# A change to a kernel

A Trainium2 kernel in Tile for eight cores. Each change is traced through the code before it is run; then its result is given, and at the end why.

## The inputs

From the reference program:

~~~python
kernel_name = 'mk_seq_preln_d1_jaxref_r4_5cbb7b'
_drawn_inputs = setup_float32
def setup_float32(seed: int=0):
    np.random.seed(seed)
    _w = jnp.asarray
    def _L0_attn_setup():
        import jax, jax.numpy as jnp
        import numpy as np
        B, S, E = (2, 1024, 256)
        H = 16
        W = 64
        def _chunk3(x):
            prev = jnp.pad(x[:, :-1], ((0, 0), (1, 0), (0, 0), (0, 0), (0, 0)))
            nxt = jnp.pad(x[:, 1:], ((0, 0), (0, 1), (0, 0), (0, 0), (0, 0)))
            return jnp.stack([prev, x, nxt], axis=-1)
        key = jax.random.key(0)
        ks = jax.random.split(key, 4)
        hs = jax.random.normal(ks[0], (B, S, E), jnp.float32)
        def lin(k):
            kw, kb = jax.random.split(k)
            return (jax.random.normal(kw, (E, E), jnp.float32) * 0.02, jax.random.normal(kb, (E,), jnp.float32) * 0.02)
        Wq, bq = lin(ks[1])
        Wk, bk = lin(ks[2])
        Wv, bv = lin(ks[3])
        return {'hidden_states': hs, 'Wq': Wq, 'bq': bq, 'Wk': Wk, 'bk': bk, 'Wv': Wv, 'bv': bv}
    _L0_attn_in = _L0_attn_setup()
    def _L0_ffn_setup():
        import jax, jax.numpy as jnp
        import numpy as np
        D = 256
        H = 1024
        E = 8
        TOPK = 2
        CAP_F = 1.25
        key = jax.random.key(0)
        ks = jax.random.split(key, 6)
        sc = 0.02
        return {'x': jax.random.normal(ks[0], (4, 512, D), jnp.float32), 'Wg': jax.random.normal(ks[1], (D, E), jnp.float32) * sc, 'bg': jnp.zeros((E,), jnp.float32), 'W1': jax.random.normal(ks[2], (E, D, H), jnp.float32) * sc, 'W2': jax.random.normal(ks[3], (E, D, H), jnp.float32) * sc, 'W3': jax.random.normal(ks[4], (E, H, D), jnp.float32) * sc}
    _L0_ffn_in = _L0_ffn_setup()
    _d = {'L0_attn_hidden_states': _L0_attn_in['hidden_states'], 'L0_attn_Wq': _L0_attn_in['Wq'], 'L0_attn_bq': _L0_attn_in['bq'], 'L0_attn_Wk': _L0_attn_in['Wk'], 'L0_attn_bk': _L0_attn_in['bk'], 'L0_attn_Wv': _L0_attn_in['Wv'], 'L0_attn_bv': _L0_attn_in['bv'], 'L0_ffn_Wg': _L0_ffn_in['Wg'], 'L0_ffn_bg': _L0_ffn_in['bg'], 'L0_ffn_W1': _L0_ffn_in['W1'], 'L0_ffn_W2': _L0_ffn_in['W2'], 'L0_ffn_W3': _L0_ffn_in['W3']}
    _x0 = _d['L0_attn_hidden_states']
    _d['L0_attn_hidden_states'] = jax.random.normal(jax.random.fold_in(jax.random.key(0), 1), (32, 512, 256), dtype=_x0.dtype)
    del _x0
    return _d
def setup_float32(seed=0):
    import zlib
    import numpy as np
    out = dict(_drawn_inputs(seed))
    spreads = {'L0_ffn_bg': (0.0, 0.749)}
    factors = {'L0_attn_Wq': 8.0,
     'L0_attn_bq': 8.0,
     'L0_attn_Wk': 8.0,
     'L0_attn_bk': 200.0,
     'L0_attn_bv': 2.787,
     'L0_ffn_Wg': 3.457,
     'L0_ffn_W1': 3.033,
     'L0_ffn_W2': 3.0,
     'L0_ffn_W3': 2.999}
    for name, (base, spread) in spreads.items():
        noise = np.random.default_rng([zlib.crc32(name.encode()), seed]).standard_normal(out[name].shape)
        drawn = base * np.exp(spread * noise) if base else spread * noise
        out[name] = jnp.asarray(drawn.astype(out[name].dtype))
    for name, factor in factors.items():
        out[name] = (out[name] * factor).astype(out[name].dtype)
    return out
def setup_inputs():
    return {k: jnp.asarray(v).astype(jnp.bfloat16) for k, v in setup_float32(0).items()}
~~~

## The kernel

This version passes the check below. Parts that the changes do not touch are left out, as marked.

~~~python
import concourse.bass as bass
import concourse.tile as tile
from concourse import mybir
from concourse.libnrt import PhysicalAddress, logical_to_physical_core_id
from concourse.masks import make_identity
from concourse.replica_groups import get_dma_mask_from_physical
from concourse.kernels.custom_comms.mesh import (
    tile_mesh_alltoall_device,
)
BF = mybir.dt.bfloat16
F16 = mybir.dt.float16
F32 = mybir.dt.float32
I32 = mybir.dt.int32
U32 = mybir.dt.uint32
ALU = mybir.AluOpType
ACTF = mybir.ActivationFunctionType
AX = mybir.AxisListType
NSTEP = 4
NE = 8
CAP = 2560
EPS = 1e-5
SLOTS = 384
VS = 2048
RW = 294
BIG = 65536.0
DEN_LO = 1e-20
DEN_HI = 1e30
GROUPS = [list(range(8))]
def input_shard_spec():
    return {}
def bc(ap, shape):
    return ap.to_broadcast(shape)
class K:
    def __init__(self, tc, ins, outs):
        self.tc = tc
        self.nc = tc.nc
        self.ins = ins
        self.out = outs[0]
    def consts(self, pool, psum):
        nc, ins = self.nc, self.ins
        self.ident = pool.tile([128, 128], F16, name="ident")
        make_identity(nc, self.ident[:])
        identb = pool.tile([128, 128], BF, name="identb")
        make_identity(nc, identb[:])
        ones = pool.tile([128, 128], F16, name="ones")
        nc.vector.memset(ones[:], 1.0)
        self.ones = ones
        def mask(name, pattern, base, cm, op):
            m = pool.tile([128, 128], F16, name=name)
            nc.gpsimd.affine_select(m[:], ones[:], pattern, op, 0.0, base=base, channel_multiplier=cm)
            return m
# ... lines 52 to 54 left out
        le16b = pool.tile([128, 128], F16, name="le16b")
# ... lines 56 to 60 left out
        self.m_eq = pool.tile([128, 128], F16, name="m_eq")
        nc.vector.tensor_copy(self.m_eq[:], tri_strict[:])
        self.m_all0 = pool.tile([128, 128], F16, name="m_all0")
        p0 = pool.tile([128, 1], F32, name="p0")
        self.p0 = p0
        pi = pool.tile([128, 1], I32, name="pi")
        nc.gpsimd.iota(pi[:], [[0, 1]], base=0, channel_multiplier=1)
        pb = pool.tile([128, 1], I32, name="pb")
# ... lines 69 to 71 left out
        self.m_pre = pool.tile([128, 128], F16, name="m_pre")
        nc.vector.tensor_scalar(self.m_pre[:], lt16[:], p0[:], None, ALU.mult)
        po = pool.tile([128, 1], I32, name="po")
        nc.vector.tensor_single_scalar(po[:], pi[:], 16, ALU.bitwise_and)
        modd = pool.tile([128, 1], F32, name="modd")
        nc.vector.tensor_single_scalar(modd[:], po[:], 0.0, ALU.not_equal)
        meven = pool.tile([128, 1], F32, name="meven")
        nc.vector.tensor_single_scalar(meven[:], po[:], 0.0, ALU.is_equal)
        self.modd, self.meven = modd, meven
        io = pool.tile([128, 4, 8], I32, name="io")
        nc.gpsimd.iota(io[:], [[0, 4], [1, 8]], base=0, channel_multiplier=0)
        self.iota8 = pool.tile([128, 4, 8], F32, name="iota8")
        nc.vector.tensor_copy(self.iota8[:], io[:])
        self.eoff = pool.tile([128, 4, 8], F32, name="eoff")
        nc.vector.tensor_single_scalar(self.eoff[:], self.iota8[:], float(VS), ALU.mult)
        i128 = pool.tile([128, 128], I32, name="i128")
        nc.gpsimd.iota(i128[:], [[1, 128]], base=0, channel_multiplier=0)
        self.iota128 = pool.tile([128, 128], F16, name="iota128")
        nc.vector.tensor_copy(self.iota128[:], i128[:])
        ih = pool.tile([128, 8, 3], I32, name="ih")
        nc.gpsimd.iota(ih[:], [[16, 8], [1, 3]], base=0, channel_multiplier=0)
        self.hlist = pool.tile([128, 24], F16, name="hlist")
        nc.vector.tensor_copy(self.hlist[:], ih[:].rearrange("p a b -> p (a b)"))
        ni = pool.tile([128, 16], I32, name="ni")
        nc.gpsimd.iota(ni[:], [[512, 4], [16, 4]], base=0, channel_multiplier=1)
        p48 = pool.tile([128, 1], I32, name="p48")
        nc.vector.tensor_single_scalar(p48[:], pi[:], 4, ALU.arith_shift_right)
        p48f = pool.tile([128, 1], F32, name="p48f")
        nc.vector.tensor_single_scalar(p48f[:], p48[:], 48.0, ALU.mult)
        self.nidx = pool.tile([128, 16], F32, name="nidx")
        nc.vector.tensor_scalar(self.nidx[:], ni[:], p48f[:], None, ALU.add)
        self.trash = pool.tile([128, 1], F32, name="trash")
        nc.vector.tensor_single_scalar(self.trash[:], pi[:], 2048.0, ALU.add)
        self.mhalf = pool.tile([128, 4], F32, name="mhalf")
        nc.gpsimd.memset(self.mhalf[:], -0.5)
        cnt = pool.tile([128, 2], I32, name="cnt")
        nc.gpsimd.iota(cnt[:, 0:1], [[0, 1]], base=0, channel_multiplier=1)
        nc.gpsimd.iota(cnt[:, 1:2], [[0, 1]], base=127, channel_multiplier=-1)
        cf = pool.tile([128, 2], F32, name="cf")
        nc.vector.tensor_copy(cf[:], cnt[:])
        ge1 = pool.tile([128, 2], F32, name="ge1")
        nc.vector.tensor_single_scalar(ge1[:], cf[:], 63.5, ALU.is_lt)
        z1 = pool.tile([128, 2], F32, name="z1")
# ... lines 115 to 117 left out
        self.npad = cf
        wT = []
        for i, nm in enumerate(["Wq", "Wk", "Wv"]):
            w = pool.tile([128, 2, 256], BF, name="wld", bufs=2)
            nc.scalar.dma_start(w[:], ins["L0_attn_" + nm][:, :].rearrange("(t p) d -> p t d", p=128))
            ps = psum.tile([128, 2, 256], BF, name="tp", tag="tp")
# ... lines 124 to 128 left out
            o = pool.tile([128, 2, 256], BF, name="wT" + nm)
# ... lines 130 to 134 left out
        self.WqT, self.WkT, self.WvT = wT
        bq16 = pool.tile([128, 2], BF, name="bq16")
# ... lines 137 to 139 left out
        self.bq = pool.tile([128, 2], F32, name="bq")
        nc.vector.tensor_single_scalar(self.bq[:], bq16[:], 0.25, ALU.mult)
        bk16 = pool.tile([128, 2], BF, name="bk16")
# ... lines 143 to 145 left out
        bk32 = pool.tile([128, 2], F32, name="bk32")
        nc.vector.tensor_single_scalar(bk32[:], bk16[:], -1.0, ALU.mult)
        hm = pool.tile([128, 8], F32, name="hm")
        nc.gpsimd.memset(hm[:], 1.0)
        hm2 = pool.tile([128, 8], F32, name="hm2")
        nc.gpsimd.affine_select(hm2[:], hm[:], [[-16, 8]], ALU.is_ge, 0.0, base=0, channel_multiplier=1)
        hm3 = pool.tile([128, 8], F32, name="hm3")
        nc.gpsimd.affine_select(hm3[:], hm2[:], [[16, 8]], ALU.is_ge, 0.0, base=15, channel_multiplier=-1)
        self.BKn = pool.tile([128, 2, 8], F16, name="BKn")
        for g in range(2):
            nc.vector.tensor_scalar(self.BKn[:, g, :], hm3[:], bk32[:, g:g + 1], None, ALU.mult)
        self.bv = pool.tile([128, 256], BF, name="bv")
        nc.scalar.dma_start(self.bv[:], ins["L0_attn_bv"][:].unsqueeze(0).to_broadcast([128, 256]))
        self.bg = pool.tile([128, 8], BF, name="bg")
        nc.scalar.dma_start(self.bg[:], ins["L0_ffn_bg"][:].unsqueeze(0).to_broadcast([128, 8]))
        self.Wg = pool.tile([128, 2, 8], BF, name="Wg")
        nc.scalar.dma_start(self.Wg[:], ins["L0_ffn_Wg"][:, :].rearrange("(k p) e -> p k e", p=128))
    def load_weights(self, pool):
        nc, ins = self.nc, self.ins
        self.W1, self.W2, self.W3 = [], [], []
        for e in range(NE):
            w1 = pool.tile([128, 2, 1024], BF, name=f"W1_{e}")
            nc.sync.dma_start(w1[:], ins["L0_ffn_W1"][e].rearrange("(k p) h -> p k h", p=128))
            w2 = pool.tile([128, 2, 1024], BF, name=f"W2_{e}")
            nc.sync.dma_start(w2[:], ins["L0_ffn_W2"][e].rearrange("(k p) h -> p k h", p=128))
            w3 = pool.tile([128, 8, 256], BF, name=f"W3_{e}")
            nc.sync.dma_start(w3[:], ins["L0_ffn_W3"][e].rearrange("(k p) d -> p k d", p=128))
            self.W1.append(w1)
            self.W2.append(w2)
            self.W3.append(w3)
    def rstd(self, pool, mv, tag):
        nc = self.nc
        ve = pool.tile([128, 4], F32, name="ve", tag=tag + "ve")
        nc.vector.tensor_single_scalar(ve[:], mv[:, :, 1], EPS, ALU.add)
        r = pool.tile([128, 4], F32, name="rs", tag=tag + "rs")
        nc.gpsimd.tensor_tensor(r[:], ve[:], self.mhalf[:], ALU.pow)
        nb = pool.tile([128, 4], F32, name="nb", tag=tag + "nb")
        nc.vector.scalar_tensor_tensor(nb[:], mv[:, :, 0], -1.0, r[:], ALU.mult, ALU.mult)
        return ve, r, nb
    def load_x(self, j):
        nc = self.nc
        x = self.ins["L0_attn_hidden_states"]
        xt = self.apool.tile([128, 4, 256], BF, name=f"xt{j}", bufs=1)
        nc.sync.dma_start(
            xt[:], x[bass.ds(self.pid + 8 * j, 1), :, :].rearrange("b (t p) d -> p (b t) d", p=128)
        )
        self.xt.append(xt)
    def front(self, j):
        nc, pool = self.nc, self.apool
        xt = self.xt[j]
        st = pool.tile([128, 4, 6], F32, name="st")
        mv = pool.tile([128, 4, 2], F32, name="mv")
        for t in range(4):
            nc.vector.bn_stats(st[:, t, :], xt[:, t, :])
            nc.vector.bn_aggr(mv[:, t, :], st[:, t, :])
        _, rs, nb = self.rstd(pool, mv, "a")
        xh = pool.tile([128, 4, 256], F16, name="xh", bufs=1)
        for t in range(4):
            nc.gpsimd.tensor_scalar(
                xh[:, t, :], xt[:, t, :], rs[:, t:t + 1], nb[:, t:t + 1], ALU.mult, ALU.add
            )
        yield
        xT = pool.tile([128, 2, 576], F16, name="xT", bufs=1)
        self.transpose_tiles(xh, xT)
        nc.vector.tensor_copy(xT[:, :, 512:576], xT[:, :, 0:64])
        yield
        QT = pool.tile([128, 2, 512], F16, name="QT")
        Kr = pool.tile([128, 2, 512], F16, name="Kr", bufs=1)
        Kb = pool.tile([128, 2, 8, 2, 64], F16, name="Kb")
        for g in range(2):
            for dst, W in ((QT, self.WqT), (Kr, self.WkT)):
                ps = self.pp.tile([128, 512], F32, name="pj", tag="pj")
                for k in range(2):
                    nc.tensor.matmul(
                        ps[:], W[:, k, g * 128:(g + 1) * 128], xT[:, k, 0:512], start=(k == 0), stop=(k == 1)
                    )
                if dst is QT:
                    nc.vector.tensor_scalar(QT[:, g, :], ps[:], self.bq[:, g:g + 1], None, ALU.add)
                else:
                    nc.scalar.copy(Kr[:, g, :], ps[:])
                    for par, m in ((0, self.meven), (1, self.modd)):
                        nc.vector.tensor_scalar(
                            Kb[:, g, :, par, :], Kr[:, g, :].rearrange("p (c i) -> p c i", i=64), m[:], None, ALU.mult
                        )
            yield
        Vb = self.Vb[j % 2]
        for w in range(4):
            sh = w // 2
            ps = self.pp.tile([128, 2, 256], F32, name="pj", tag="pj")
            for ci in range(2):
                c = 4 * (w % 2) + 2 * ci + sh
                for k in range(2):
                    nc.tensor.matmul(
                        ps[:, ci, :], xT[:, k, c * 64:c * 64 + 128], self.WvT[:, k, :], start=(k == 0), stop=(k == 1)
                    )
            for par in range(2):
                lo = par * 64
                c = 4 * (w % 2) + sh + par
                src = ps[lo:lo + 64, :, :].rearrange("p c (r q d) -> p c r q d", q=2, d=16)[:, :, :, par, :]
                bvs = self.bv[lo:lo + 64, :].rearrange("p (r q d) -> p r q d", q=2, d=16)[:, :, par, :]
                if c < 6:
                    nc.vector.tensor_tensor(
                        Vb[lo:lo + 64, c:c + 3:2, :, par * 17:par * 17 + 16],
                        src,
                        bvs.unsqueeze(1).to_broadcast([64, 2, 8, 16]),
                        ALU.add,
                    )
                else:
                    for ci in range(2):
                        nc.vector.tensor_tensor(
                            Vb[lo:lo + 64, (c + 2 * ci) % 8, :, par * 17:par * 17 + 16], src[:, ci], bvs, ALU.add
                        )
            if w % 2 == 1:
                yield
        pad = self.pad[j % 2]
        for mi, m in ((0, 0), (1, 3)):
            ps = self.pp.tile([128, 16], F32, name="pj", tag="pj")
            for g in range(2):
                nc.tensor.matmul(
                    ps[:, g * 8:(g + 1) * 8], QT[:, g, m * 128:(m + 1) * 128], self.BKn[:, g, :], start=True, stop=True
                )
            nc.scalar.activation(pad[:, m, :], ps[:], ACTF.Exp)
            nc.vector.tensor_scalar(pad[:, m, :], pad[:, m, :], self.npad[:, mi:mi + 1], None, ALU.mult)
        self.fr.append((xt, QT, Kb, Vb, pad))
        yield
    def scores(self, j, g, k):
        nc = self.nc
        xt, QT, Kb, Vb, pad = self.fr[j]
        P = self.P[g]
        lo = 128 if k == 0 else 64
        hi = 384 if k == 3 else 448
        tiles = [self.psS.tile([128, 2, 512], F32, name=f"S{h}", tag=f"S{h}") for h in range(2)]
        for h in range(2):
            for ci in range(2):
                c = 2 * k + ci
                q0 = max(0, c - 1) * 64
                q1 = min(8, c + 2) * 64
                base = 64 if ci == 0 else 256
                if c == 0:
                    base = 128
                for r in (2 * h, 2 * h + 1):
                    nc.tensor.matmul(
                        tiles[h][:, r % 2, base:base + (q1 - q0)],
                        Kb[r * 32:(r + 1) * 32, g, c, :, :],
                        QT[r * 32:(r + 1) * 32, g, q0:q1],
                        start=True,
                        stop=True,
                    )
            nc.scalar.activation(P[:, 2 * h:2 * h + 2, k, lo:hi], tiles[h][:, :, lo:hi], ACTF.Exp)
    def pv(self, j, g, m):
        nc, pool = self.nc, self.apool
        xt, QT, Kb, Vb, pad = self.fr[j]
        P = self.P[g]
        if g == 0 and m == 0:
            self.at.append(pool.tile([128, 4, 256], F32, name="at"))
            self.dn.append(pool.tile([128, 64], F32, name="dn"))
        po = self.po.tile([128, 136], F32, name="po", tag="po")
        for r in range(4):
            srcs = [(P[:, r, m, 128:256], 2 * m), (P[:, r, m, 256:384], 2 * m + 1)]
            if m > 0:
                srcs.append((P[:, r, m - 1, 384:512], 2 * m - 1))
            if m < 3:
                srcs.append((P[:, r, m + 1, 0:128], 2 * m + 2))
            for i, (l, c) in enumerate(srcs):
                nc.tensor.matmul(
                    po[:, r * 34:(r + 1) * 34], l, Vb[:, c, g * 4 + r, :], start=(i == 0), stop=(i == len(srcs) - 1)
                )
        self.evac = (j, g, m, po)
    def finish_pv(self):
        if self.evac is None:
            return
        nc, pool = self.nc, self.apool
        j, g, m, po = self.evac
        self.evac = None
        at, dn, pad = self.at[j], self.dn[j], self.fr[j][4]
        pov = po[:].rearrange("p (h d) -> p h d", d=17)
        den = dn[:, (m * 2 + g) * 8:(m * 2 + g + 1) * 8]
        nc.vector.tensor_tensor(den, pov[:, :, 16], pad[:, m, g * 8:(g + 1) * 8], ALU.add)
        rec = pool.tile([128, 8], F32, name="rec")
        nc.vector.reciprocal(rec[:], den)
        nc.vector.tensor_tensor(
            at[:, m, g * 128:(g + 1) * 128].rearrange("p (h d) -> p h d", d=16),
            pov[:, :, 0:16],
            rec[:].unsqueeze(2).to_broadcast([128, 8, 16]),
            ALU.mult,
        )
    def attention(self):
        E = mybir.EngineType
        for _ in self.front(0):
            pass
        self.load_weights(self.wts)
        self.evac = None
        with self.tc.manual_schedule(engines={E.PE, E.Activation, E.DVE, E.Pool}):
            posts, nxt, i = [], iter(()), 0
            while i < 8 * NSTEP + 4 or posts:
                self.finish_pv()
                if i < 8 * NSTEP:
                    j, r = divmod(i, 8)
                    if r == 0:
                        nxt = self.front(j + 1) if j + 1 < NSTEP else iter(())
                    self.scores(j, r // 4, r % 4)
                if i % 8 == 1 and 8 < i < 8 * NSTEP + 4:
                    posts.append(self.post(i // 8 - 1))
                posts = [p for p in posts if next(p, 0) is None]
                next(nxt, None)
                if 4 <= i < 8 * NSTEP + 4:
                    j, r = divmod(i - 4, 8)
                    self.pv(j, r // 4, r % 4)
                i += 1
    def transpose_tiles(self, src, dst):
        nc = self.nc
        ps = self.pp.tile([128, 2, 512], F16, name="tp", tag="pj")
        for t in range(4):
            for k in range(2):
                nc.tensor.transpose(
                    ps[:, k, t * 128:(t + 1) * 128], src[:, t, k * 128:(k + 1) * 128], self.ident[:]
                )
        nc.vector.tensor_copy(dst[:, :, 0:512], ps[:])
    def post(self, j):
        nc, pool = self.nc, self.apool
        xt, x1, dn = self.xt[j], self.at[j], self.dn[j]
        st = pool.tile([128, 4, 6], F32, name="st2")
        mv = pool.tile([128, 4, 2], F32, name="mv2")
        for t in range(5):
            if t > 0:
                nc.vector.bn_stats(st[:, t - 1, :], x1[:, t - 1, :])
                nc.vector.bn_aggr(mv[:, t - 1, :], st[:, t - 1, :])
            if t < 4:
                nc.gpsimd.tensor_tensor(x1[:, t, :], x1[:, t, :], xt[:, t, :], ALU.add)
                yield
        ve, rs, nb = self.rstd(pool, mv, "b")
        snd = pool.tile([128, 4, RW], F16, name="snd")
        for t in range(4):
            nc.gpsimd.tensor_scalar(
                snd[:, t, 0:256], x1[:, t, :], rs[:, t:t + 1], nb[:, t:t + 1], ALU.mult, ALU.add
            )
        nc.vector.tensor_mul(mv[:, :, 1], ve[:], rs[:])
        nc.vector.tensor_copy(snd[:, :, 290:292], mv[:])
        nc.vector.tensor_sub(snd[:, :, 292:294], mv[:], snd[:, :, 290:292])
        gd = pool.tile([128, 2, 64], F32, name="gd")
        bad = pool.tile([128, 1], F32, name="bad")
        nc.vector.tensor_single_scalar(gd[:, 0, :], dn[:], DEN_LO, ALU.is_ge)
        nc.vector.scalar_tensor_tensor(gd[:, 1, :], dn[:], DEN_HI, gd[:, 0, :], ALU.is_le, ALU.mult)
        nc.vector.tensor_reduce(bad[:], gd[:, 1, :], AX.X, ALU.min)
        nc.vector.tensor_scalar(
            snd[:, :, 264:265], bad[:].unsqueeze(1).to_broadcast([128, 4, 1]), -1.0, 1.0, ALU.mult, ALU.add
        )
        yield
        yield
        xT = pool.tile([128, 2, 512], F16, name="x2T", bufs=1)
        self.transpose_tiles(snd, xT)
        yield
        pg = self.rt.tile([128, 4, 8], F32, name="pg", tag="rt")
        for t in range(4):
            for k in range(2):
                nc.tensor.matmul(
                    pg[:, t, :], xT[:, k, t * 128:(t + 1) * 128], self.Wg[:, k, :], start=(k == 0), stop=(k == 1)
                )
        lg = pool.tile([128, 4, 8], F32, name="lg")
        nc.vector.tensor_tensor(lg[:], pg[:], self.bg[:].unsqueeze(1).to_broadcast([128, 4, 8]), ALU.add)
        mx = pool.tile([128, 4, 8], F32, name="mx")
        mi = pool.tile([128, 4, 8], U32, name="mi")
        for t in range(4):
            nc.vector.max(mx[:, t, :], lg[:, t, :])
            nc.vector.max_index(mi[:, t, :], mx[:, t, :], lg[:, t, :])
        mf = pool.tile([128, 4, 2], F32, name="mf")
        nc.vector.tensor_copy(mf[:], mi[:, :, 0:2])
        dv = pool.tile([128, 4], F32, name="dv")
        nc.vector.tensor_sub(dv[:], mx[:, :, 1], mx[:, :, 0])
        th = pool.tile([128, 4], F32, name="th")
        nc.scalar.activation(th[:], dv[:], ACTF.Tanh, scale=0.5)
        yield
        w1 = pool.tile([128, 4], F32, name="w1")
        nc.vector.tensor_scalar(w1[:], th[:], -0.5, 0.5, ALU.mult, ALU.add)
        w2 = pool.tile([128, 4], F32, name="w2")
        nc.vector.tensor_scalar(w2[:], th[:], 0.5, 0.5, ALU.mult, ALU.add)
        S = [128, 4, 8]
        o1 = pool.tile(S, F32, name="o1")
        o2 = pool.tile(S, F32, name="o2")
        nc.vector.tensor_tensor(o1[:], self.iota8[:], mf[:, :, 0:1].to_broadcast(S), ALU.is_equal)
        nc.vector.tensor_tensor(o2[:], self.iota8[:], mf[:, :, 1:2].to_broadcast(S), ALU.is_equal)
        nc.vector.tensor_add(snd[:, :, 256:264], o1[:], o2[:])
        nc.vector.tensor_tensor(o1[:], o1[:], w1[:].unsqueeze(2).to_broadcast(S), ALU.mult)
        nc.vector.tensor_tensor(o2[:], o2[:], w2[:].unsqueeze(2).to_broadcast(S), ALU.mult)
        nc.vector.tensor_add(snd[:, :, 265:273], o1[:], o2[:])
        pc = self.rt.tile([128, 4, 8], F32, name="pc", tag="rt")
        pt = self.po.tile([128, 9], F32, name="ptot", tag="po")
        for t in range(4):
            for u in range(t + 1):
                nc.tensor.matmul(
                    pc[:, t, :],
                    (self.tri_incl if u == t else self.ones)[:],
                    snd[:, u, 256:264],
                    start=(u == 0),
                    stop=(u == t),
                )
        for u in range(4):
            nc.tensor.matmul(pt[:], self.ones[:], snd[:, u, 256:265], start=(u == 0), stop=(u == 3))
        nc.vector.tensor_copy(snd[:, :, 273:281], pc[:])
        nc.vector.tensor_copy(snd[:, :, 281:290], pt[:].unsqueeze(1).to_broadcast([128, 4, 9]))
        yield
        rcv = self.apool.tile([128, 4, RW], F16, name="rcv")
        tile_mesh_alltoall_device(
            self.tc, rcv[:], snd[:], "R (S p) t f -> S (R p) t f", replica_groups=GROUPS
        )
        yield
        yield
        S = [128, 4, 8]
        lab = rcv[:, :, 256:264]
        pr = self.rt.tile([128, 7, 9], F32, name="pr", tag="rt")
        for t in range(4):
            for u in range(4):
                m = self.m_le if u < t else (self.m_eq if u == t else self.m_lt)
                nc.tensor.matmul(pr[:, t, 0:8], m[:], rcv[:, u, 256:264], start=(u == 0), stop=(u == 3))
        for u in range(4):
            nc.tensor.matmul(pr[:, 4, 0:8], self.ones[:], rcv[:, u, 256:264], start=(u == 0), stop=(u == 3))
        nc.tensor.matmul(pr[:, 5, :], self.m_pre[:], rcv[:, 0, 281:290], start=True, stop=True)
        nc.tensor.matmul(pr[:, 6, :], self.m_all0[:], rcv[:, 0, 281:290], start=True, stop=True)
        slot = pool.tile(S, F32, name="slot")
        nc.vector.tensor_tensor(slot[:], pr[:, 0:4, 0:8], self.eoff[:], ALU.add)
        nc.vector.tensor_tensor(slot[:], slot[:], self.base_loc[:].unsqueeze(1).to_broadcast(S), ALU.add)
        gp = pool.tile([128, 8], F32, name="gp")
        nc.vector.tensor_tensor(gp[:], pr[:, 5, 0:8], self.base_glb[:, 0:8], ALU.add)
        seq = pool.tile(S, F32, name="seq")
        nc.vector.tensor_tensor(seq[:], rcv[:, :, 273:281], gp[:].unsqueeze(1).to_broadcast(S), ALU.add)
        nc.vector.tensor_single_scalar(seq[:], seq[:], CAP + 0.5, ALU.is_lt)
        nc.vector.tensor_mul(rcv[:, :, 265:273], rcv[:, :, 265:273], seq[:])
        nc.vector.tensor_tensor(self.base_loc[:], pr[:, 4, 0:8], self.base_loc[:], ALU.add)
        nc.vector.tensor_tensor(self.base_glb[:], pr[:, 6, :], self.base_glb[:], ALU.add)
        ia = pool.tile([128, 2, 4], F32, name="ia")
        lb = pool.tile(S, F32, name="lb")
        tmp = pool.tile(S, F32, name="tmp")
# ... lines 478 to 480 left out
        tmp2 = pool.tile(S, F32, name="tmp2")
        nc.vector.tensor_sub(tmp2[:], slot[:], lb[:])
        nc.vector.tensor_reduce(ia[:, 1, :], tmp2[:], AX.X, ALU.max)
        ii = pool.tile([128, 2, 4], I32, name="ii")
        nc.vector.tensor_copy(ii[:], ia[:])
        hl = pool.tile([128, 2, 2, 4], I32, name="hl")
        nc.vector.tensor_single_scalar(hl[:, 0], ii[:], 7, ALU.arith_shift_right)
        nc.vector.tensor_single_scalar(hl[:, 1], ii[:], 127, ALU.bitwise_and)
        hf = pool.tile([128, 2, 2, 4], F32, name="hf")
        nc.vector.tensor_copy(hf[:], hl[:])
        wv = pool.tile([128, 2, 4], F32, name="wv")
        ea = pool.tile(S, F32, name="ea")
        em = pool.tile([128, 4], F32, name="em")
        nc.vector.tensor_add(ea[:], self.iota8[:], lb[:])
        nc.vector.tensor_reduce(em[:], ea[:], AX.X, ALU.min)
        nc.vector.tensor_tensor(ea[:], self.iota8[:], em[:].unsqueeze(2).to_broadcast(S), ALU.is_equal)
        nc.vector.tensor_mul(ea[:], ea[:], rcv[:, :, 265:273])
        nc.vector.tensor_reduce(wv[:, 0, :], ea[:], AX.X, ALU.add)
        nc.vector.tensor_sub(ea[:], rcv[:, :, 265:273], ea[:])
        nc.vector.tensor_reduce(wv[:, 1, :], ea[:], AX.X, ALU.add)
        pi = self.rt.tile([128, 2, 24], F32, name="pi", tag="rt")
        yield
        eq = pool.tile([128, 8, 24], F16, name="eq")
        nc.vector.tensor_tensor(
            eq[:], self.hlist[:].unsqueeze(1).to_broadcast([128, 8, 24]),
            hf[:, 0].rearrange("p a t -> p (a t)").unsqueeze(2).to_broadcast([128, 8, 24]), ALU.is_equal,
        )
        vals = pool.tile([128, 2, 4, 2], F16, name="vals")
# ... lines 509 to 511 left out
        oh = pool.tile([128, 8, 2, 24], F16, name="oh", bufs=1)
# ... lines 513 to 516 left out
        for i in range(8):
            a, t = i // 4, i % 4
            ol = pool.tile([128, 128], F16, name="ol", bufs=4)
# ... lines 520 to 528 left out
        ms = pool.tile([128, 4, 2], F32, name="ms")
        nc.vector.tensor_add(ms[:], rcv[:, :, 290:292], rcv[:, :, 292:294])
        res = pool.tile([128, 4, 256], BF, name="res", bufs=1)
# ... lines 532 to 535 left out
        for t in range(4):
            nc.scalar.dma_start(self.nview(self.yy, j, t), res[:, t, :])
    def nview(self, d, j, t):
        return d[j * 512:(j + 1) * 512, :].rearrange("(r t p) f -> t r p f", r=8, t=4)[t]
    def finish_route(self, pool):
        nc = self.nc
        nc.vector.tensor_copy(self.gidx[:], self.info[:, 0, :])
        d = pool.tile([128, 24], F32, name="d")
        z = pool.tile([128, 24], F32, name="z")
        nc.vector.tensor_single_scalar(z[:], self.info[:, 1, :], 0.0, ALU.is_equal)
        nc.vector.tensor_scalar(d[:], self.info[:, 0, :], -1.0, self.trash[:], ALU.mult, ALU.add)
        nc.vector.tensor_mul(d[:], d[:], z[:])
        nc.vector.tensor_add(d[:], d[:], self.info[:, 0, :])
        nc.vector.tensor_copy(self.didx[:], d[:])
    def ffn(self, e):
        nc, pool = self.nc, self.fpool
        NT = SLOTS // 128
        xr = pool.tile([128, NT, 256], F16, name="xr")
# ... lines 554 to 560 left out
        ps = self.ptf.tile([128, 2, SLOTS], F16, name="ftp", tag="ftp")
# ... lines 562 to 566 left out
        XT = pool.tile([128, 2, SLOTS], F16, name="XT")
        nc.vector.tensor_copy(XT[:], ps[:])
        h = pool.tile([128, 8, SLOTS], BF, name="h")
        for hh in range(8):
            pa = self.pab.tile([128, SLOTS], F32, name="pa", tag="pa")
            pb = self.pab.tile([128, SLOTS], F32, name="pb", tag="pb")
# ... lines 573 to 580 left out
            sl = pool.tile([128, SLOTS], F32, name="sl", bufs=3)
            nc.scalar.activation(sl[:], pa[:], ACTF.Silu)
            nc.vector.tensor_tensor(h[:, hh, :], sl[:], pb[:], ALU.mult)
        for i in range(NT):
            py = self.pyp.tile([128, 256], F32, name="py", tag="py")
# ... lines 586 to 589 left out
            y = pool.tile([128, 256], BF, name="y", bufs=4)
# ... lines 591 to 598 left out
    def run(self):
        nc, tc = self.nc, self.tc
        self.pid = nc.sync.partition_id()
        with tc.sbuf_pool(name="cst", bufs=1) as cst, tc.tile_pool(name="dram", bufs=1, space=bass.MemoryType.DRAM) as dram:
            xin = dram.tile([2048, 256], F16, name="xin")
            yy = dram.tile([2176, 256], BF, name="yy")
            self.xin, self.yy = xin, yy
            self.info = cst.tile([128, 2, 24], F32, name="info")
            self.gidx = cst.tile([128, 24], I32, name="gidx")
            self.didx = cst.tile([128, 24], I32, name="didx")
            self.base_loc = cst.tile([128, 8], F32, name="base_loc")
            self.base_glb = cst.tile([128, 9], F32, name="base_glb")
            nc.vector.memset(self.base_loc[:], 0.0)
            nc.vector.memset(self.base_glb[:], 0.0)
            with tc.psum_pool(name="pt0", bufs=1) as pt0:
                self.consts(cst, pt0)
            zt = cst.tile([128, 256], BF, name="zt")
            nc.gpsimd.memset(zt[:], 0.0)
            nc.gpsimd.dma_start(yy[2048:2176, :], zt[:])
            with tc.sbuf_pool(name="wts", bufs=1) as wts:
                with tc.sbuf_pool(name="att", bufs=2) as apool, tc.sbuf_pool(name="att1", bufs=1) as ap1, \
                        tc.psum_pool(name="psS", bufs=1) as psS, tc.psum_pool(name="pp", bufs=2) as pp, \
                        tc.psum_pool(name="rt", bufs=1) as rt, tc.psum_pool(name="po", bufs=1) as po:
                    self.apool, self.psS, self.pp, self.rt, self.po = apool, psS, pp, rt, po
                    self.P = [ap1.tile([128, 4, 4, 512], BF, name=f"P{g}") for g in range(2)]
                    self.Vb = [ap1.tile([128, 8, 8, 34], F16, name=f"Vb{g}") for g in range(2)]
                    self.pad = [ap1.tile([128, 4, 16], F32, name=f"pad{g}") for g in range(2)]
                    for g in range(2):
                        nc.gpsimd.memset(self.P[g][:, :, :, 0:64], 0.0)
                        nc.gpsimd.memset(self.P[g][:, :, :, 448:512], 0.0)
                        nc.gpsimd.memset(self.Vb[g][:], 0.0)
                        nc.gpsimd.memset(self.Vb[g][0:64, :, :, 16:17], 1.0)
                        nc.gpsimd.memset(self.Vb[g][64:128, :, :, 33:34], 1.0)
                        nc.gpsimd.memset(self.pad[g][:], 0.0)
                    self.xt, self.fr, self.at, self.dn = [], [], [], []
                    for j in range(NSTEP):
                        self.load_x(j)
                    self.wts = wts
                    self.attention()
                self.finish_route(cst)
                with tc.sbuf_pool(name="ffn", bufs=2) as fpool, tc.psum_pool(name="pab", bufs=2) as pab, \
                        tc.psum_pool(name="ptf", bufs=1) as ptf, tc.psum_pool(name="pyp", bufs=2) as pyp:
                    self.fpool, self.pab, self.ptf, self.pyp = fpool, pab, ptf, pyp
                    for e in range(NE):
                        self.ffn(e)
            with tc.sbuf_pool(name="fin", bufs=1) as fp:
                fa = fp.tile([128, 8, 4096], BF, name="fa")
                self.gather0(fa)
                ov = self.out.rearrange("b (t r p) d -> r (b t) (p d)", r=8, p=16)
                with tc.If(self.pid == 0):
                    for r in range(8):
                        nc.sync.dma_start(ov[r], fa[:, r, :])
    def gather0(self, fa):
        tc = self.tc
        src = self.yy[0:2048, :].rearrange("(p i) f -> p (i f)", p=128)
        with tc.collective(replica_groups=GROUPS, shared_outs=[fa[:]], sems=1) as cc:
            for arm in tc.SwitchCoreId([mybir.EngineType.Pool], n=256):
# ... lines 656 to 663 left out
                if me == 0:
                    cc.wait_inc(cc.sems[0], sum(m.bit_count() for m in masks), acquire=[fa[:]])
def kernel(tc, ins, outs):
    K(tc, ins, outs).run()
~~~

## The check

Each version is built for the chip and then run in the instruction-level simulator with its race detector on. The run must end, and the outputs must be finite and agree with the reference within bounds. A version can fail by a data race, a semaphore race, a deadlock, NaN or inf, wrong values, a read of memory that it has not written, or a refusal by the build. The simulator fills memory that was never written with NaN and refuses most reads of bytes that still belong to an earlier tile. Tile gives a tile its slot at its first write; tiles of one tag take their slots in the order in which the code first writes them, while other ready work may be reordered; a deadlock over slots is found when the kernel is built.

## Change 1, to the kernel above

~~~diff
--- before.py
+++ after.py
@@ -180,7 +180,8 @@
         r = pool.tile([128, 4], F32, name="rs", tag=tag + "rs")
         nc.gpsimd.tensor_tensor(r[:], ve[:], self.mhalf[:], ALU.pow)
         nb = pool.tile([128, 4], F32, name="nb", tag=tag + "nb")
-        nc.vector.scalar_tensor_tensor(nb[:], mv[:, :, 0], -1.0, r[:], ALU.mult, ALU.mult)
+        nc.gpsimd.tensor_tensor(nb[:], mv[:, :, 0], r[:], ALU.mult)
+        nc.gpsimd.tensor_scalar(nb[:], nb[:], -1.0, None, ALU.mult)
         return ve, r, nb
     def load_x(self, j):
         nc = self.nc
@@ -195,78 +196,95 @@
         xt = self.xt[j]
         st = pool.tile([128, 4, 6], F32, name="st")
         mv = pool.tile([128, 4, 2], F32, name="mv")
+        yield
         for t in range(4):
             nc.vector.bn_stats(st[:, t, :], xt[:, t, :])
+        for t in range(4):
             nc.vector.bn_aggr(mv[:, t, :], st[:, t, :])
         _, rs, nb = self.rstd(pool, mv, "a")
+        yield
+        yield
         xh = pool.tile([128, 4, 256], F16, name="xh", bufs=1)
         for t in range(4):
             nc.gpsimd.tensor_scalar(
                 xh[:, t, :], xt[:, t, :], rs[:, t:t + 1], nb[:, t:t + 1], ALU.mult, ALU.add
             )
         yield
+        yield
+        yield
+        yield
         xT = pool.tile([128, 2, 576], F16, name="xT", bufs=1)
-        self.transpose_tiles(xh, xT)
+        tp = self.transposes(xh)
+        yield
+        nc.vector.tensor_copy(xT[:, :, 0:512], tp[:])
         nc.vector.tensor_copy(xT[:, :, 512:576], xT[:, :, 0:64])
         yield
         QT = pool.tile([128, 2, 512], F16, name="QT")
-        Kr = pool.tile([128, 2, 512], F16, name="Kr", bufs=1)
         Kb = pool.tile([128, 2, 8, 2, 64], F16, name="Kb")
+        pad = self.pad[j % 2]
+        Vb = self.Vb[j % 2]
+        self.fr.append((xt, QT, Kb, Vb, pad))
         for g in range(2):
-            for dst, W in ((QT, self.WqT), (Kr, self.WkT)):
+            pss = []
+            for W in (self.WqT, self.WkT):
                 ps = self.pp.tile([128, 512], F32, name="pj", tag="pj")
                 for k in range(2):
                     nc.tensor.matmul(
                         ps[:], W[:, k, g * 128:(g + 1) * 128], xT[:, k, 0:512], start=(k == 0), stop=(k == 1)
                     )
-                if dst is QT:
-                    nc.vector.tensor_scalar(QT[:, g, :], ps[:], self.bq[:, g:g + 1], None, ALU.add)
-                else:
-                    nc.scalar.copy(Kr[:, g, :], ps[:])
-                    for par, m in ((0, self.meven), (1, self.modd)):
-                        nc.vector.tensor_scalar(
-                            Kb[:, g, :, par, :], Kr[:, g, :].rearrange("p (c i) -> p c i", i=64), m[:], None, ALU.mult
+                pss.append(ps)
+            yield
+            Kr = pool.tile([128, 512], F16, name="Kr")
+            nc.scalar.copy(Kr[:], pss[1][:])
+            nc.vector.tensor_scalar(QT[:, g, :], pss[0][:], self.bq[:, g:g + 1], None, ALU.add)
+            for par, m in ((0, self.meven), (1, self.modd)):
+                nc.vector.tensor_scalar(
+                    Kb[:, g, :, par, :], Kr[:].rearrange("p (c i) -> p c i", i=64), m[:], None, ALU.mult
+                )
+            yield
+        for w2 in range(2):
+            pss = []
+            for w in (2 * w2, 2 * w2 + 1):
+                sh = w // 2
+                ps = self.pp.tile([128, 2, 256], F32, name="pj", tag="pj")
+                for ci in range(2):
+                    c = 4 * (w % 2) + 2 * ci + sh
+                    for k in range(2):
+                        nc.tensor.matmul(
+                            ps[:, ci, :], xT[:, k, c * 64:c * 64 + 128], self.WvT[:, k, :],
+                            start=(k == 0), stop=(k == 1),
                         )
+                pss.append(ps)
             yield
-        Vb = self.Vb[j % 2]
-        for w in range(4):
-            sh = w // 2
-            ps = self.pp.tile([128, 2, 256], F32, name="pj", tag="pj")
-            for ci in range(2):
-                c = 4 * (w % 2) + 2 * ci + sh
-                for k in range(2):
-                    nc.tensor.matmul(
-                        ps[:, ci, :], xT[:, k, c * 64:c * 64 + 128], self.WvT[:, k, :], start=(k == 0), stop=(k == 1)
-                    )
-            for par in range(2):
-                lo = par * 64
-                c = 4 * (w % 2) + sh + par
-                src = ps[lo:lo + 64, :, :].rearrange("p c (r q d) -> p c r q d", q=2, d=16)[:, :, :, par, :]
-                bvs = self.bv[lo:lo + 64, :].rearrange("p (r q d) -> p r q d", q=2, d=16)[:, :, par, :]
-                if c < 6:
-                    nc.vector.tensor_tensor(
-                        Vb[lo:lo + 64, c:c + 3:2, :, par * 17:par * 17 + 16],
-                        src,
-                        bvs.unsqueeze(1).to_broadcast([64, 2, 8, 16]),
-                        ALU.add,
-                    )
-                else:
-                    for ci in range(2):
+            for w, ps in zip((2 * w2, 2 * w2 + 1), pss):
+                sh = w // 2
+                for par in range(2):
+                    lo = par * 64
+                    c = 4 * (w % 2) + sh + par
+                    src = ps[lo:lo + 64, :, :].rearrange("p c (r q d) -> p c r q d", q=2, d=16)[:, :, :, par, :]
+                    bvs = self.bv[lo:lo + 64, :].rearrange("p (r q d) -> p r q d", q=2, d=16)[:, :, par, :]
+                    if c < 6:
                         nc.vector.tensor_tensor(
-                            Vb[lo:lo + 64, (c + 2 * ci) % 8, :, par * 17:par * 17 + 16], src[:, ci], bvs, ALU.add
+                            Vb[lo:lo + 64, c:c + 3:2, :, par * 17:par * 17 + 16],
+                            src,
+                            bvs.unsqueeze(1).to_broadcast([64, 2, 8, 16]),
+                            ALU.add,
                         )
-            if w % 2 == 1:
-                yield
-        pad = self.pad[j % 2]
+                    else:
+                        for ci in range(2):
+                            nc.vector.tensor_tensor(
+                                Vb[lo:lo + 64, (c + 2 * ci) % 8, :, par * 17:par * 17 + 16], src[:, ci], bvs, ALU.add
+                            )
+            yield
+        ps = self.pp.tile([128, 2, 16], F32, name="pj", tag="pj")
         for mi, m in ((0, 0), (1, 3)):
-            ps = self.pp.tile([128, 16], F32, name="pj", tag="pj")
             for g in range(2):
                 nc.tensor.matmul(
-                    ps[:, g * 8:(g + 1) * 8], QT[:, g, m * 128:(m + 1) * 128], self.BKn[:, g, :], start=True, stop=True
-                )
-            nc.scalar.activation(pad[:, m, :], ps[:], ACTF.Exp)
-            nc.vector.tensor_scalar(pad[:, m, :], pad[:, m, :], self.npad[:, mi:mi + 1], None, ALU.mult)
-        self.fr.append((xt, QT, Kb, Vb, pad))
+                    ps[:, mi, g * 8:(g + 1) * 8], QT[:, g, m * 128:(m + 1) * 128], self.BKn[:, g, :],
+                    start=True, stop=True,
+                )
+        yield
+        nc.scalar.activation(pad[:], ps[:], ACTF.Exp)
         yield
     def scores(self, j, g, k):
         nc = self.nc
@@ -320,7 +338,13 @@
         at, dn, pad = self.at[j], self.dn[j], self.fr[j][4]
         pov = po[:].rearrange("p (h d) -> p h d", d=17)
         den = dn[:, (m * 2 + g) * 8:(m * 2 + g + 1) * 8]
-        nc.vector.tensor_tensor(den, pov[:, :, 16], pad[:, m, g * 8:(g + 1) * 8], ALU.add)
+        if m in (0, 3):
+            nc.vector.scalar_tensor_tensor(
+                den, pad[:, m // 3, g * 8:(g + 1) * 8], self.npad[:, m // 3:m // 3 + 1], pov[:, :, 16],
+                ALU.mult, ALU.add,
+            )
+        else:
+            nc.vector.tensor_copy(den, pov[:, :, 16])
         rec = pool.tile([128, 8], F32, name="rec")
         nc.vector.reciprocal(rec[:], den)
         nc.vector.tensor_tensor(
@@ -331,28 +355,30 @@
         )
     def attention(self):
         E = mybir.EngineType
-        for _ in self.front(0):
-            pass
-        self.load_weights(self.wts)
-        self.evac = None
         with self.tc.manual_schedule(engines={E.PE, E.Activation, E.DVE, E.Pool}):
-            posts, nxt, i = [], iter(()), 0
+            self.evac = None
+            for _ in self.front(0):
+                pass
+            self.load_weights(self.wts)
+            fronts, posts, i = [], [], 0
+            def run(gens):
+                return [p for p in gens if next(p, 0) is None]
             while i < 8 * NSTEP + 4 or posts:
                 self.finish_pv()
+                if i % 8 == 0 and i < 8 * NSTEP - 8:
+                    fronts.append(self.front(i // 8 + 1))
+                if i % 8 == 1 and 8 < i < 8 * NSTEP + 4:
+                    posts.append(self.post(i // 8 - 1))
+                posts, fronts = run(posts), run(fronts)
                 if i < 8 * NSTEP:
                     j, r = divmod(i, 8)
-                    if r == 0:
-                        nxt = self.front(j + 1) if j + 1 < NSTEP else iter(())
                     self.scores(j, r // 4, r % 4)
-                if i % 8 == 1 and 8 < i < 8 * NSTEP + 4:
-                    posts.append(self.post(i // 8 - 1))
-                posts = [p for p in posts if next(p, 0) is None]
-                next(nxt, None)
+                posts, fronts = run(posts), run(fronts)
                 if 4 <= i < 8 * NSTEP + 4:
                     j, r = divmod(i - 4, 8)
                     self.pv(j, r // 4, r % 4)
                 i += 1
-    def transpose_tiles(self, src, dst):
+    def transposes(self, src):
         nc = self.nc
         ps = self.pp.tile([128, 2, 512], F16, name="tp", tag="pj")
         for t in range(4):
@@ -360,7 +386,7 @@
                 nc.tensor.transpose(
                     ps[:, k, t * 128:(t + 1) * 128], src[:, t, k * 128:(k + 1) * 128], self.ident[:]
                 )
-        nc.vector.tensor_copy(dst[:, :, 0:512], ps[:])
+        return ps
     def post(self, j):
         nc, pool = self.nc, self.apool
         xt, x1, dn = self.xt[j], self.at[j], self.dn[j]
@@ -370,6 +396,7 @@
             if t > 0:
                 nc.vector.bn_stats(st[:, t - 1, :], x1[:, t - 1, :])
                 nc.vector.bn_aggr(mv[:, t - 1, :], st[:, t - 1, :])
+            yield
             if t < 4:
                 nc.gpsimd.tensor_tensor(x1[:, t, :], x1[:, t, :], xt[:, t, :], ALU.add)
                 yield
@@ -379,9 +406,6 @@
             nc.gpsimd.tensor_scalar(
                 snd[:, t, 0:256], x1[:, t, :], rs[:, t:t + 1], nb[:, t:t + 1], ALU.mult, ALU.add
             )
-        nc.vector.tensor_mul(mv[:, :, 1], ve[:], rs[:])
-        nc.vector.tensor_copy(snd[:, :, 290:292], mv[:])
-        nc.vector.tensor_sub(snd[:, :, 292:294], mv[:], snd[:, :, 290:292])
         gd = pool.tile([128, 2, 64], F32, name="gd")
         bad = pool.tile([128, 1], F32, name="bad")
         nc.vector.tensor_single_scalar(gd[:, 0, :], dn[:], DEN_LO, ALU.is_ge)
@@ -391,9 +415,17 @@
             snd[:, :, 264:265], bad[:].unsqueeze(1).to_broadcast([128, 4, 1]), -1.0, 1.0, ALU.mult, ALU.add
         )
         yield
+        nc.vector.tensor_mul(mv[:, :, 1], ve[:], rs[:])
+        nc.vector.tensor_copy(snd[:, :, 290:292], mv[:])
+        nc.vector.tensor_sub(snd[:, :, 292:294], mv[:], snd[:, :, 290:292])
+        yield
+        for _ in range(6 if j < NSTEP - 1 else 0):
+            yield
         yield
         xT = pool.tile([128, 2, 512], F16, name="x2T", bufs=1)
-        self.transpose_tiles(snd, xT)
+        tp = self.transposes(snd)
+        yield
+        nc.vector.tensor_copy(xT[:], tp[:])
         yield
         pg = self.rt.tile([128, 4, 8], F32, name="pg", tag="rt")
         for t in range(4):
@@ -401,6 +433,7 @@
                 nc.tensor.matmul(
                     pg[:, t, :], xT[:, k, t * 128:(t + 1) * 128], self.Wg[:, k, :], start=(k == 0), stop=(k == 1)
                 )
+        yield
         lg = pool.tile([128, 4, 8], F32, name="lg")
         nc.vector.tensor_tensor(lg[:], pg[:], self.bg[:].unsqueeze(1).to_broadcast([128, 4, 8]), ALU.add)
         mx = pool.tile([128, 4, 8], F32, name="mx")
@@ -412,43 +445,46 @@
         nc.vector.tensor_copy(mf[:], mi[:, :, 0:2])
         dv = pool.tile([128, 4], F32, name="dv")
         nc.vector.tensor_sub(dv[:], mx[:, :, 1], mx[:, :, 0])
-        th = pool.tile([128, 4], F32, name="th")
-        nc.scalar.activation(th[:], dv[:], ACTF.Tanh, scale=0.5)
-        yield
-        w1 = pool.tile([128, 4], F32, name="w1")
-        nc.vector.tensor_scalar(w1[:], th[:], -0.5, 0.5, ALU.mult, ALU.add)
-        w2 = pool.tile([128, 4], F32, name="w2")
-        nc.vector.tensor_scalar(w2[:], th[:], 0.5, 0.5, ALU.mult, ALU.add)
         S = [128, 4, 8]
         o1 = pool.tile(S, F32, name="o1")
         o2 = pool.tile(S, F32, name="o2")
         nc.vector.tensor_tensor(o1[:], self.iota8[:], mf[:, :, 0:1].to_broadcast(S), ALU.is_equal)
         nc.vector.tensor_tensor(o2[:], self.iota8[:], mf[:, :, 1:2].to_broadcast(S), ALU.is_equal)
         nc.vector.tensor_add(snd[:, :, 256:264], o1[:], o2[:])
+        yield
+        th = pool.tile([128, 4], F32, name="th")
+        nc.scalar.activation(th[:], dv[:], ACTF.Tanh, scale=0.5)
+        yield
+        w1 = pool.tile([128, 4], F32, name="w1")
+        nc.vector.tensor_scalar(w1[:], th[:], -0.5, 0.5, ALU.mult, ALU.add)
+        w2 = pool.tile([128, 4], F32, name="w2")
+        nc.vector.tensor_scalar(w2[:], th[:], 0.5, 0.5, ALU.mult, ALU.add)
         nc.vector.tensor_tensor(o1[:], o1[:], w1[:].unsqueeze(2).to_broadcast(S), ALU.mult)
         nc.vector.tensor_tensor(o2[:], o2[:], w2[:].unsqueeze(2).to_broadcast(S), ALU.mult)
         nc.vector.tensor_add(snd[:, :, 265:273], o1[:], o2[:])
-        pc = self.rt.tile([128, 4, 8], F32, name="pc", tag="rt")
-        pt = self.po.tile([128, 9], F32, name="ptot", tag="po")
+        yield
+        pc = self.rt.tile([128, 5, 9], F32, name="pc", tag="rt")
         for t in range(4):
             for u in range(t + 1):
                 nc.tensor.matmul(
-                    pc[:, t, :],
+                    pc[:, t, 0:8],
                     (self.tri_incl if u == t else self.ones)[:],
                     snd[:, u, 256:264],
                     start=(u == 0),
                     stop=(u == t),
                 )
         for u in range(4):
-            nc.tensor.matmul(pt[:], self.ones[:], snd[:, u, 256:265], start=(u == 0), stop=(u == 3))
-        nc.vector.tensor_copy(snd[:, :, 273:281], pc[:])
-        nc.vector.tensor_copy(snd[:, :, 281:290], pt[:].unsqueeze(1).to_broadcast([128, 4, 9]))
+            nc.tensor.matmul(pc[:, 4, :], self.ones[:], snd[:, u, 256:265], start=(u == 0), stop=(u == 3))
+        yield
+        nc.vector.tensor_copy(snd[:, :, 273:281], pc[:, 0:4, 0:8])
+        nc.vector.tensor_copy(snd[:, :, 281:290], pc[:, 4:5, :].to_broadcast([128, 4, 9]))
         yield
         rcv = self.apool.tile([128, 4, RW], F16, name="rcv")
         tile_mesh_alltoall_device(
             self.tc, rcv[:], snd[:], "R (S p) t f -> S (R p) t f", replica_groups=GROUPS
         )
-        yield
+        for _ in range(3 if j < NSTEP - 1 else 1):
+            yield
         yield
         S = [128, 4, 8]
         lab = rcv[:, :, 256:264]
@@ -461,6 +497,7 @@
             nc.tensor.matmul(pr[:, 4, 0:8], self.ones[:], rcv[:, u, 256:264], start=(u == 0), stop=(u == 3))
         nc.tensor.matmul(pr[:, 5, :], self.m_pre[:], rcv[:, 0, 281:290], start=True, stop=True)
         nc.tensor.matmul(pr[:, 6, :], self.m_all0[:], rcv[:, 0, 281:290], start=True, stop=True)
+        yield
         slot = pool.tile(S, F32, name="slot")
         nc.vector.tensor_tensor(slot[:], pr[:, 0:4, 0:8], self.eoff[:], ALU.add)
         nc.vector.tensor_tensor(slot[:], slot[:], self.base_loc[:].unsqueeze(1).to_broadcast(S), ALU.add)
@@ -500,6 +537,7 @@
         nc.vector.tensor_reduce(wv[:, 1, :], ea[:], AX.X, ALU.add)
         pi = self.rt.tile([128, 2, 24], F32, name="pi", tag="rt")
         yield
+        yield
         eq = pool.tile([128, 8, 24], F16, name="eq")
         nc.vector.tensor_tensor(
             eq[:], self.hlist[:].unsqueeze(1).to_broadcast([128, 8, 24]),
@@ -622,14 +660,13 @@
                     self.apool, self.psS, self.pp, self.rt, self.po = apool, psS, pp, rt, po
                     self.P = [ap1.tile([128, 4, 4, 512], BF, name=f"P{g}") for g in range(2)]
                     self.Vb = [ap1.tile([128, 8, 8, 34], F16, name=f"Vb{g}") for g in range(2)]
-                    self.pad = [ap1.tile([128, 4, 16], F32, name=f"pad{g}") for g in range(2)]
+                    self.pad = [ap1.tile([128, 2, 16], F32, name=f"pad{g}") for g in range(2)]
                     for g in range(2):
                         nc.gpsimd.memset(self.P[g][:, :, :, 0:64], 0.0)
                         nc.gpsimd.memset(self.P[g][:, :, :, 448:512], 0.0)
                         nc.gpsimd.memset(self.Vb[g][:], 0.0)
                         nc.gpsimd.memset(self.Vb[g][0:64, :, :, 16:17], 1.0)
                         nc.gpsimd.memset(self.Vb[g][64:128, :, :, 33:34], 1.0)
-                        nc.gpsimd.memset(self.pad[g][:], 0.0)
                     self.xt, self.fr, self.at, self.dn = [], [], [], []
                     for j in range(NSTEP):
                         self.load_x(j)
~~~

### Trace

1. Hunks in order.
 - `rstd`: `nb` moves from one vector instruction to two Pool instructions.
 - `front`: more yields. `transposes` returns its PSUM tile. `Kr` becomes `[128, 512]` with the pool's two bufs. `fr.append` moves up. Pairs of `pj` tiles live across a yield. One `[128, 2, 16]` pad tile is used, and `pad` takes the bare Exp.
 - `finish_pv`: the `npad` product moves here.
 - `attention`: `front(0)` and the weight loads move inside `manual_schedule`. There are two generator rounds per `i`.
 - `post`: more yields. `ptot` (tag `po`) merges into `pc` `[128, 5, 9]` in tag `rt`.
 - `run`: `pad` shrinks to `[128, 2, 16]` and its memset goes.

2. `rstd`. Is `nc.gpsimd.tensor_tensor(nb[:], mv[:, :, 0], r[:], ALU.mult)` legal on Pool? All operands are F32 in SBUF, and the Trainium skill bars GpSimd from PSUM. The in-place multiply by -1.0 stays on each partition's own core, and Tile orders the pair. The value equals the old one. In `post`, `mv[:, :, 1]` is overwritten later, but `nb` uses column 0. Closed.

3. Half-step clock: H = 2i for the round before `scores`, 2i+1 for the one after. Front j+1 starts at H = 16j. Its segments by resume number are: 1 stats, 3 `xh`, 7 transposes, 8 copy, 9 PE g0, 10 reads, 11 PE g1, 12 reads, 13 V matmuls, 14 reads, 15 V matmuls, 16 reads, 17 pad matmuls, 18 Exp. `scores(j+1, 0, 0)` is at i = 8j+8, between segments 16 and 17. QT and Kb are complete at 12, and `fr` was appended at 9. Front 1 starts at i=0, front 3 at i=16. Its Exp lands at H = 32+18 = 50, i=25, and the first `finish_pv` of j=3 is at i=29. Order holds.

4. Does early V or pad writing hit data still needed by step j-1, which shares `Vb[j % 2]`? Front j+1 writes Vb first at H=16j+14, i=8j+7. The last `pv(j-1)` is at i = 8(j-1)+11 = 8j+3. Pad is written at i=8j+9, and the last `finish_pv` of j-1 is at i=8j+4. `pv(j+1)` begins at i=8j+12, after segment 16 at i=8j+8. Both closed by these trips.

5. Single-buffer tiles when front j+1 (segments 16 to 18) overlaps front j+2 (0 to 2): `xh` is rewritten at segment 3 and was last read at 7 of the earlier front; `xT` is rewritten at 8 and was last read at 15. QT and Kb have two bufs: QT(j+2) is first written at i=8j+13, and `scores(j)` ended at i=8j+7. No reuse comes early. `Kr` costs 2 x 1024 bytes against 2048 before, so space does not grow.

6. Post segments. Stats and adds fill 0 to 8: adds at 1, 3, 5, 7 and stats at 2, 4, 6, 8. Segment 9 has `rstd` and `gd`, and 10 has the mean and deviation. For j<3: transposes 18, copy 19, `pg` 20, read 21, Tanh 22, weights 23, `pc` 24, read 25, all-to-all 26, `pr` 30, read 31, the `pi` segment 33. For j=3: transposes 12, `pg` 14, `pc` 18, all-to-all 20, `pr` 22, read 23, `pi` 25. Post j starts at H=16j+18.

7. Is x1 complete when added? Add t runs at i = 8j+9+t in the second round. `pv(j, 1, t)` is at i = 8j+8+t, and its `finish_pv` is at the top of i = 8j+9+t. For t=0, j=0: pv at i=8, evacuation at i=9, add at H=19. For t=3: evacuation at i=12, add after it. `dn` is complete at i=8j+12, and segment 9 runs at i=8j+13. Closed.

8. Can slots of `pj` (two) deadlock under a fixed engine order? Front allocations fall at H mod 16 = 7, 9, 11, 13, 15, 1, each read one half-step later, and at most two tiles are held. Post transposes for j<3 fall at 16j+36, mod 16 = 4, read at 5. The pad tile at 1 is read at 2. So no third tile is written while two await later reads. Post 3 transposes at H=78, with no front left; post 2's last `pj` was at 68. Closed.

9. The `rt` tag has one slot: a write by one post between another's write and read could make DVE wait on itself. The dangerous case is `pi`, written within one segment and, if its left-out reads sit there, read there too. `pi(0)` is at H=51, when post 1 is at segment 17 with no `rt` tile written yet. `pi(1)` at 67 is the same. `pi(2)` is at H=83: `pg(3)` is written at 80 and read at 81, `pc(3)` is written at 84. Free at 83.
 `pr(2)` and `pg(3)` share H=80. Post 2 runs first, so `pr` is written, then `pg` waits. At 81 post 2's DVE reads of `pr` precede post 3's read of `pg`. `finish_pv` has nothing after i=36, so DVE needs no PE work behind `pg`. Closed by list order in `run(posts)`.

10. `po` now holds only `pv` tiles: `finish_pv` at the top of each `i` reads before the next `pv`. For `psS`, Exp follows its matmuls in `scores`. Total PSUM is 4+2+1+1 = 8 banks, as earlier.

11. Accumulation in `pc`: five groups share a bank, each run to its stop before the next start. The Trainium skill's PSUM page says a first matmul clears bits across the bank, not data, so finished columns survive. The pad tile's four groups are single matmuls. Readers take `pc[:, 0:4, 0:8]` and `pc[:, 4:5, :]`; column 8 of rows 0 to 3, never written, is not read.

12. `pad`: without the memset, are all bytes written? Exp covers `pad[:]` from a wholly written `[128, 2, 16]`. `m // 3` maps 0 to 0 and 3 to 1, matching the old `mi`. Rows m=1, 2 use a copy, where the old addend was zero. `scalar_tensor_tensor` has one PSUM tensor, `pov[:, :, 16]`, within the one-PSUM-input rule; `npad` is a pointer scalar in SBUF. The product is the former one.

13. Tiles reused across posts: `snd(3)` is written at H=75, and `snd(1)` was sent at 60 with its post done at 68. `rcv(3)` is at 86, `rcv(1)` finished at 68. `x2T(3)` is written at 79 after `pg(2)` at 70. `at(j+2)` is first written at i=8j+21, after segment 9 of post j at i=8j+13. `base_loc` updates stay in order: post 2 at 81, post 3 at 89.

14. `front(0)` inside the manual region runs in written order, each pair of `pj` tiles read before the next pair. Weight loads are on the sync queue, which is not among the ordered engines, and their tiles have own slots. Left-out lines of `consts` and of the `pi` segment are unchanged.

15. Forecast: no step ended in a fault. The riskiest new access is the interleaved `pr(2)`/`pg(3)` use of the single `rt` slot at H=80, closed by `posts, fronts = run(posts), run(fronts)` serving post 2's reads first. Residual doubt rests in the builder's handling of fixed order and slots. A pass is expected.

Verdict before the run: it passes the check (chance of passing: 83 in 100).

### Result

The version passed the check.

## Why change 1 passed

A near version deadlocked:

~~~text
concourse.bass_interp.DeadlockException: Deadlock detected!
Tile pj_1052 (needed by I-1053, InstMatmult from kernel.py::253) is waiting for a slot of tag 'pj' (without tag= or offset=, a tile's tag is its name) of pool 'pp' (bufs=2); all of that tag's slots are held by pj_1047, tp_1038.
If the tiles on a line above must be live at the same time, raise bufs= for their tag or give some of them another tag.
Core 0, ins I-1054, InstMatmult from kernel.py::253 deadlocked waiting for instruction I-1053, InstMatmult from kernel.py::253 to start in instruction I-1054
[cut]
~~~

From that version to this one:

~~~diff
--- before.py
+++ after.py
@@ -420,5 +420,6 @@
         nc.vector.tensor_sub(snd[:, :, 292:294], mv[:], snd[:, :, 290:292])
         yield
-        yield
+        for _ in range(6 if j < NSTEP - 1 else 0):
+            yield
         yield
         xT = pool.tile([128, 2, 512], F16, name="x2T", bufs=1)
@@ -483,5 +484,5 @@
             self.tc, rcv[:], snd[:], "R (S p) t f -> S (R p) t f", replica_groups=GROUPS
         )
-        for _ in range(3):
+        for _ in range(3 if j < NSTEP - 1 else 1):
             yield
         yield
~~~

The tightest place is tag `pj`, two slots in pool `pp`, written by both generators while PE and DVE run in written order.

In the near version the post's transposes were segment 13, half-step 16j+31. Post 0 therefore wrote `tp` at 31. Front 2, started at 16, reached segment 15 at 31 too and needed two `pj` tiles for its second V pair. Posts run first, so `tp` and the first `pj` filled the slots and the second `pj` waited. That matches "all of that tag's slots are held by pj_1047, tp_1038".

The reads freeing them come at 32. Between lies `pv` at i=15 on PE, and `finish_pv` opens i=16 on DVE, ahead of those reads. It needs the `pv` matmuls queued behind the blocked PE instruction, which closes the circle. The DVE half is likely; the message names only the slots and PE.

Here `for _ in range(6 if j < NSTEP - 1 else 0):` moves the transposes to 16j+36 and their copy to 16j+37. Front writes fall at 7, 9, 11, 13, 15 and 1 modulo 16, each read one half-step later, so 4 and 5 are free. Post 3 transposes at 78, after the last front.

The rule is from the code and message: under fixed engine order, a slot's release must not sit behind work that needs what is queued behind the waiting instruction.

On a chip. No chip run of this version is shown, and a pass in the simulator leaves that open.

The trace in hindsight. The forecast was right. Step 8 decided it: post transposes at 4 modulo 16, read at 5, never meet a front pair. Step 8 counted slots but did not mention that `finish_pv` on DVE waits for `pv` on PE across each trip, the likely reason an overlap becomes a cycle and not a delay; step 9 used that dependence for `rt`. The pass settles for this build the doubt in step 15 about fixed order and slots. Steps 9 and 14 rested partly on left-out lines, the reads of `pi` and parts of `consts`.

To carry over. When yields shift a generator against another that shares a PSUM tag under a fixed engine order, tabulate each write and read by half-step, and check that no read that frees a slot is queued behind work needing what is queued behind the instruction that waits for it.
